# A change to a kernel

A Trainium2 kernel in raw Bass. Each change is traced through the code before it is run; then its result is given, and at the end why.

## The inputs

The reference program's inputs, by name, type and shape:

~~~text
L0_attn_X: float32 [8, 512, 128]
L0_attn_W_in: float32 [128, 4096]
L0_attn_b_in: float32 [4096]
L0_attn_W_out: float32 [1024, 128]
L0_attn_b_out: float32 [128]
L0_ffn_Wr: float32 [48, 128]
L0_ffn_W1: float32 [48, 4, 128, 128]
L0_ffn_b1: float32 [48, 4, 128]
L0_ffn_W2: float32 [48, 4, 128, 32]
L0_ffn_b2: float32 [48, 4, 32]
L1_attn_ln_g: float32 [128]
L1_attn_ln_b: float32 [128]
L1_attn_Wq: float32 [128, 128]
L1_attn_bq: float32 [128]
L1_attn_Wk: float32 [128, 128]
L1_attn_bk: float32 [128]
L1_attn_Wv: float32 [128, 128]
L1_attn_bv: float32 [128]
L1_attn_Wp: float32 [128, 128]
L1_attn_Wo: float32 [128, 128]
L1_attn_bo: float32 [128]
L1_attn_u_bias: float32 [16, 8]
L1_attn_v_bias: float32 [16, 8]
L1_ffn_gate_w: float32 [128, 8]
L1_ffn_w0: float32 [128, 128]
L1_ffn_b0: float32 [128]
L1_ffn_w1: float32 [128, 128]
L1_ffn_b1: float32 [128]
~~~

## The kernel

This version passes the check below. Parts that the changes do not touch are left out, as marked.

~~~python
from collections import deque
from contextlib import ExitStack
import numpy as np
import concourse.bass as bass
from concourse import mybir
ALU = mybir.AluOpType
ACT = mybir.ActivationFunctionType
F32 = mybir.dt.float32
U32 = mybir.dt.uint32
AX_X = mybir.AxisListType.X
P = 128
LN_EPS = 1e-5
POW_EPS = 1e-4
class Line:
    def __init__(self, name, new_sem, in_order=False):
        self.name, self.new_sem, self.in_order, self.last = name, new_sem, in_order, None
        self.queue, self.waited = [], {}
        self.stage("start")
    def stage(self, stage):
        self.sem, self.count = self.new_sem(f"{self.name}_{stage}"), 0
    def wait(self, *tickets):
        for t in tickets:
            if t is None:
                continue
            sem, value = t
            if self.waited.get(sem.name, 0) < value:
                self.waited[sem.name] = value
                self.queue.append(lambda e, s=sem, v=value: e.wait_ge(s, v))
    def do(self, emit, *needs, signal=True):
        self.wait(*needs, self.last if self.in_order else None)
        if not signal:
            self.queue.append(emit)
            return None
        self.count += 1
        sem = self.sem
        self.queue.append(lambda e: emit(e).then_inc(sem, 1))
        self.last = (sem, self.count)
        return self.last
    def dma(self, lane, out, in_, *needs):
        self.wait(*needs)
        lane.total += 16
        self.queue.append(lambda e: e.dma_start(out, in_).then_inc(lane.sem, 16))
        return (lane.sem, lane.total)
    def play(self, engine):
        for step in self.queue:
            step(engine)
class Lane:
    def __init__(self, sem):
        self.sem, self.total = sem, 0
class Machine:
    def __init__(self, nc, ctx):
        self.nc, self.ctx = nc, ctx
        self.pe = Line("pe", self.semaphore)
        self.act = Line("act", self.semaphore)
        self.dve = Line("dve", self.semaphore)
        self.pool = Line("pool", self.semaphore, in_order=True)
        self.sp = Line("sp", self.semaphore)
        self.stage_ctx = None
    def semaphore(self, name):
        return self.ctx.enter_context(self.nc.semaphore(name))
    def lane(self, name):
        return Lane(self.semaphore(name))
    def sb(self, name, shape, dt=F32):
        return self.ctx.enter_context(self.nc.sbuf_tensor(name, shape, dt))
    def stage_sb(self, name, shape, dt=F32):
        return self.stage_ctx.enter_context(self.nc.sbuf_tensor(name, shape, dt))
    def stage(self, name):
        for line in (self.pe, self.act, self.dve, self.pool, self.sp):
            line.stage(name)
    def close_stage(self):
        lines = (self.pe, self.act, self.dve, self.pool)
        last = [(line.sem, line.count) for line in lines if line.count]
        for line in lines + (self.sp,):
            line.wait(*[t for t in last if t[0] is not line.sem])
            line.wait(*[t for t in last if t[0] is line.sem])
    def matmul(self, out, lhsT, rhs, *needs, start=True, stop=True, signal=True):
        return self.pe.do(lambda e: e.matmul(out, lhsT, rhs, start=start, stop=stop), *needs, signal=signal)
    def transpose(self, out, in_, ident, *needs, signal=True):
        return self.pe.do(lambda e: e.transpose(out, in_, ident), *needs, signal=signal)
    def activate(self, out, in_, func, *needs, **kw):
        return self.act.do(lambda e: e.activation(out, in_, func, **kw), *needs)
    def load_table(self, name):
        self.act.do(lambda e: e.preload_act_table_set(name), signal=False)
    def scalar_op(self, line, out, in_, s1, s2, op0, op1, *needs):
        if op1 is None:
            return line.do(lambda e: e.tensor_scalar(out, in_, s1, None, op0), *needs)
        return line.do(lambda e: e.tensor_scalar(out, in_, s1, s2, op0, op1), *needs)
    def tensor_op(self, line, out, a, b, op, *needs):
        return line.do(lambda e: e.tensor_tensor(out, a, b, op), *needs)
    def copy(self, line, out, in_, *needs):
        return line.do(lambda e: e.tensor_copy(out, in_), *needs)
    def memset(self, line, out, value, *needs):
        return line.do(lambda e: e.memset(out, value), *needs)
def make_constants(m):
    k = m.k = {}
    k["ident"], k["ones"] = m.sb("ident", [P, P]), m.sb("ones", [P, P])
    k["eps"] = m.sb("eps_cols", [P, 4])
    a = m.memset(m.pool, k["ident"][:, :], 0.0)
    m.pool.wait(a)
    m.pool.do(lambda e: e.affine_select(out=k["ident"][:, :], in_=k["ident"][:, :], compare_op=ALU.not_equal,
                                        fill=1.0, base=0, pattern=[[-1, P]], channel_multiplier=1))
    m.memset(m.pool, k["ones"][:, :], 1.0)
    m.memset(m.pool, k["eps"][:, 0:1], POW_EPS)
    m.memset(m.pool, k["eps"][:, 1:2], LN_EPS)
    k["ready"] = m.memset(m.pool, k["eps"][:, 2:3], 0.0)
def row_moments(m, x, tmp, n, *needs):
    stats, mv = tmp[0:2]
    for i in range(n):
        t = m.dve.do(lambda e, i=i: e.bn_stats(stats[:, i, :], x[:, i, :]), *needs, *tmp[4])
    m.dve.wait(t)
    for i in range(n):
        t = m.dve.do(lambda e, i=i: e.bn_aggr(mv[:, i, :], stats[:, i, :]))
    return t
def inverse_deviation(m, tmp, n, t):
    _, mv, lg, rstd = tmp[0:4]
    t = m.activate(lg[:, 0:n], mv[:, 0:n, 1], ACT.Ln, t, m.k["ready"], bias=m.k["eps"][:, 1:2])
    return m.activate(rstd[:, 0:n], lg[:, 0:n], ACT.Exp, t, scale=-0.5, bias=m.k["eps"][:, 2:3])
def normalise_rows(m, x, out, tmp, n, t, *needs):
    mv, rstd = tmp[1], tmp[3]
    for i in range(n):
        r = m.scalar_op(m.dve, out[:, i, :], x[:, i, :], mv[:, i, 0:1], rstd[:, i:i + 1],
                        ALU.subtract, ALU.mult, t, *needs)
    tmp[4][:] = [r]
    return r
def ln_buffers(make, name, n):
    return (make(name + "_stats", [P, n, 6]), make(name + "_mv", [P, n, 2]),
            make(name + "_lg", [P, n]), make(name + "_rstd", [P, n]), [])
def distance_attention(m, d, x1):
    B, T, D = d["X"].shape
    H, E = 16, 64
    G = 4
    NG = H // G
    NT = T // P
    sb = m.stage_sb
    k = m.k
    W = sb("a_W_in", [P, 4, H, E])
# ... lines 137 to 140 left out
    bv = sb("a_bv", [P, H, E])
    bo = sb("a_bo", [P, D])
    pick = sb("a_pick", [P, 2, 32])
    X = sb("a_X", [P, 2, NT, D])
    XT = sb("a_XT", [P, T])
    QA = sb("a_QA", [E + 2, 2, G, T])
    KA = sb("a_KA", [E + 2, 2, G, T])
    GT = sb("a_GT", [P, 3, 2, T])
    V = sb("a_V", [P, 2, NT, G, E])
    SQ = sb("a_SQ", [P, 2, 2, T])
    sums_out = sb("a_sums_out", [P, T])
    S = sb("a_S", [P, 2, G, NT, T])
    W2 = sb("a_W2", [P, 2, T])
    WS = sb("a_WS", [P, G, T])
    RR = sb("a_RR", [P, 2, T])
    HT = sb("a_HT", [P, H // 2, T])
# ... lines 157 to 170 left out
    t = m.memset(m.pool, pick[:, :, :], 0.0)
    m.pool.wait(t)
    for odd in range(2):
        half = slice(E * odd, E * odd + E)
# ... lines 175 to 192 left out
    unit_ready, d2_done, w_done, pv_done = {}, {}, {}, {}
# ... lines 194 to 197 left out
    def prj_bank():
        i = turn["prj"]
        turn["prj"] = 1 - i
        return i, prj_ps[:, i, :], prj_free[i]
    def load_x(b):
        if b < B and b > 0:
            t_x[b % 2] = m.sp.dma(l_x[b % 2], X[:, b % 2, :, :], d["X"][b].rearrange("(n p) d -> p n d", p=P),
                                  x_used.get(b - 2))
    def transpose_x(b):
        i, bank, free = prj_bank()
        for n in range(NT):
            t = m.transpose(bank[:, n * P:(n + 1) * P], X[:, b % 2, n, :], k["ident"][:, :], t_x[b % 2], free,
                            k["ready"], signal=n == NT - 1)
        xT_ready[b] = m.copy(m.dve, XT[:, :], bank, t, xT_used.get(b - 1))
        prj_free[i] = xT_ready[b]
# ... lines 213 to 216 left out
        for part in parts:
# ... lines 218 to 240 left out
        i, bank, free = prj_bank()
        for part in range(2):
# ... lines 243 to 247 left out
        for part, dst in ((0, QA), (1, KA)):
# ... lines 249 to 258 left out
        for half in range(2):
# ... lines 260 to 271 left out
        for half in range(2):
# ... lines 273 to 289 left out
    def weights(u, h):
        s = u % 2
        flat = S[:, s, h, :, :].rearrange("p n t -> p (n t)")
        t = m.activate(flat, flat, ACT.Ln, d2_done[u, h], k["ready"], bias=k["eps"][:, 0:1])
        w_done[u, h] = m.activate(flat, flat, ACT.Exp, t, scale=-2.0, bias=k["eps"][:, 2:3])
    def sum_tiles(u, h):
        s = u % 2
        m.tensor_op(m.pool, W2[:, :, :], S[:, s, h, 0:2, :], S[:, s, h, 2:4, :], ALU.add, w_done[u, h])
        ws_done[u, h] = m.tensor_op(m.pool, WS[:, h, :], W2[:, 0, :], W2[:, 1, :], ALU.add, ws_used[h])
# ... lines 299 to 308 left out
        pv_done[u] = t
        for odd, h in enumerate(heads):
# ... lines 311 to 317 left out
    def divide_pair(u, pr):
        v, c = to_divide[u, pr]
        a = m.activate(RR[:, pr, :], pv_ps[:, 1, :], ACT.Ln, c, rr_used[pr], bias=k["eps"][:, 0:1])
        pv_free[1] = a
        inverse[u, pr] = m.activate(RR[:, pr, :], RR[:, pr, :], ACT.Exp, a, scale=-1.0, bias=k["eps"][:, 2:3])
    def normalise_pair(u, pr):
        ht = HT[:, 2 * (u % NG) + pr, :]
        rr_used[pr] = ht_ready[0] = m.tensor_op(m.dve, ht, ht, RR[:, pr, :], ALU.mult, inverse[u, pr],
                                                to_divide[u, pr][0])
    to_divide, gate_ready, inverse = {}, {}, {}
    rr_used, ht_ready, ws_used, ws_done = [None, None], [None], [None] * G, {}
    def finish_batch(b):
        Y = X[:, b % 2]
        for n in range(NT):
            t_xb = m.tensor_op(m.pool, Y[:, n, :], Y[:, n, :], bo[:, :], ALU.add, t_b, t_x[b % 2], xT_ready[b])
        i, bank, free = prj_bank()
# ... lines 334 to 341 left out
    def normalise_batch(b):
        o = x1[:, b * NT:(b + 1) * NT, :]
        r = x_used[b] = normalise_rows(m, X[:, b % 2], o, tmp, NT, inverse_deviation(m, tmp, NT, moments[0]))
        load_x(b + 2)
        rows = slice(b * T, (b + 1) * T)
        m.sp.dma(out_lane[0], m.x1_dram[rows, :].rearrange("(n p) d -> p n d", p=P), o, r)
        m.sp.dma(out_lane[1], m.acc_dram[0][rows, :].rearrange("(n p) d -> p n d", p=P), o, r)
# ... lines 349 to 357 left out
        now, before, after = u < units, 0 < u <= units, u + 1 < units
# ... lines 359 to 400 left out
def route(m, d, x1):
    E, D = d["Wr"].shape
    T = x1.shape[1] * P
    C = int(1.5 * T / E)
    HALF = T // 2
    k, sb = m.k, m.stage_sb
# ... lines 407 to 410 left out
    L = sb("r_L", [P, HALF])
# ... lines 412 to 426 left out
    lane = m.lane("r_l")
# ... lines 428 to 435 left out
        bank = ps[0][:, q % 2, :]
# ... lines 437 to 476 left out
NACC = 4
def experts(m, d, beside):
    E, NS, D, M = d["W1"].shape
    K = d["W2"].shape[3]
    k, sb = m.k, m.stage_sb
    NB = 8
# ... lines 483 to 495 left out
    half = E * NS // 2
# ... lines 497 to 502 left out
    def load_weights(e):
        i = e % NB
        m.sp.wait(w_used.get(e - NB))
        m.sp.dma(l_w[i], W1[:, i, :, :], d["W1"][e].rearrange("s d m -> d s m"))
        m.sp.dma(l_w[i], W2[:, i, :, :], d["W2"][e].rearrange("s m k -> m s k"))
        t_w[e] = m.sp.dma(l_w[i], b2[:, i, :], d["b2"][e].rearrange("(a s) k -> a (s k)", a=1))
    def gather(e):
        i = e % NB
        m.pool.wait(m.routed, *m.x1_stored, xg_used.get(e - NB))
        lane = l_g[i]
        lane.total += 16
        m.pool.queue.append(lambda g, e=e, i=i, lane=lane: g.indirect_dma_start(
            xg[:, i, :], None, m.x1_dram[:, :], bass.IndirectOffsetOnAxis(m.token[:, e:e + 1], 0)).then_inc(lane.sem, 16))
        t_g[e] = (lane.sem, lane.total)
    evac = {}
    ps_free = {}
    def transpose_in(e):
        i = e % NB
        bank = m.ps[0][:, e % 2, 0:P]
        t = m.transpose(bank, xg[:, i, :], k["ident"][:, :], t_g[e], ps_free.get(("x", e % 2)), t_b1T)
        xg_used[e] = t
        v = m.copy(m.dve, xgT[:, i, :], bank, t, w_used.get(e - NB))
        ps_free["x", e % 2] = v
        evac[e] = v
    def hidden(e):
        i = e % NB
        bank = m.ps[1][:, e % 2, :]
        for s in range(NS):
            t = m.matmul(bank[:, s * P:(s + 1) * P], W1[:, i, s, :], xgT[:, i, :], t_w[e], evac[e],
                         ps_free.get(("h", e % 2)), signal=s == NS - 1)
        for s in range(NS):
            a = m.activate(hT[:, i, s, :], bank[:, s * P:(s + 1) * P], ACT.Gelu, t, t_b1T, w_used.get(e - NB),
                           bias=b1T[:, e * NS + s:e * NS + s + 1])
        ps_free["h", e % 2] = a
        return a
    def output(e, a):
        i, j = e % NB, e % NACC
        bank = m.ps[2][:, e % 2, 0:NS * K]
# ... lines 541 to 546 left out
        v = m.scalar_op(m.dve, y[:, j, :], bank, m.share[:, e:e + 1], None, ALU.mult, None, t, m.share_ready,
                        y_sent.get(e - NACC))
        ps_free["y", e % 2] = v
        lane = l_s[j]
        m.pool.wait(v, y_sent.get(e - NACC), *m.x1_stored, m.zeroed)
        lane.total += 16
        m.pool.queue.append(lambda g, e=e, j=j, lane=lane: g.indirect_dma_start(
            m.acc_dram[j][:, :], bass.IndirectOffsetOnAxis(m.token[:, e:e + 1], 0), y[:, j, :], None,
            compute_op=ALU.add).then_inc(lane.sem, 16))
        y_sent[e] = (lane.sem, lane.total)
    act_done = {}
    for e in range(NB - 1):
        load_weights(e)
    yield
    for e in range(NB - 1):
        gather(e)
    transpose_in(0)
    for e in range(E + 1):
# ... lines 565 to 573 left out
        if e == NB:
            beside()
    m.scattered = [y_sent[e] for e in range(E - NACC, E)]
    yield
class Joiner:
    def __init__(self, m, x2):
        self.m, self.x2 = m, x2
        sb = m.stage_sb
        self.A = sb("j_A", [P, 1, NACC, 4, P])
        self.tmp = ln_buffers(sb, "j_ln", 4)
        self.lane = m.lane("j_l")
        self.used, self.ready = None, {}
    def steps(self, b, x2_free=None):
        m, NT = self.m, 4
        a = self.A[:, 0]
        m.pool.wait(*m.scattered, self.used)
        for j in range(NACC):
            t = m.pool.dma(self.lane, a[:, j], m.acc_dram[j][b * NT * P:(b + 1) * NT * P, :]
                           .rearrange("(n p) d -> p n d", p=P))
        yield
        u = m.tensor_op(m.dve, a[:, 0], a[:, 0], a[:, 1], ALU.add, t)
        v = m.tensor_op(m.dve, a[:, 2], a[:, 2], a[:, 3], ALU.add)
        t = m.tensor_op(m.dve, a[:, 0], a[:, 0], a[:, 2], ALU.add, u, v)
        t = row_moments(m, a[:, 0], self.tmp, NT, t)
        yield
        t = inverse_deviation(m, self.tmp, NT, t)
        self.used = self.ready[b] = normalise_rows(m, a[:, 0], self.x2[:, b % 3], self.tmp, NT, t, x2_free)
        yield
def relative_attention(m, d, dffn, out, x1):
    B, T, D, H = 8, 512, 128, 16
    DH = D // H
    NT = T // P
    HB = H // 2
    SCALE = float(DH) ** -0.5
    LEFT = [(0, 0, 3), (1, 3, 2), (2, 5, 1)]
    RIGHT = [(0, 0), (1, 1), (2, 2), (0, 3), (1, 4), (0, 5)]
    ROWS = 6 * DH
    BF16 = mybir.dt.bfloat16
    k, sb = m.k, m.stage_sb
    Wq, Wk, Wp, Wv, Wo = (sb("c_" + n, [P, D]) for n in ("Wq", "Wk", "Wp", "Wv", "Wo"))
    rows = sb("c_rows", [1, 6, D])
    cols = sb("c_cols", [P, 6])
    bv, bo = sb("c_bv", [P, D]), sb("c_bo", [P, D])
    peT = sb("c_peT", [P, T])
    PART = sb("c_PART", [P, 3, 3, T], BF16)
    RES = sb("c_RES", [P, 2, T])
    QU = sb("c_QU", [P, 2, HB, T], BF16)
    QV = sb("c_QV", [P, 2, HB, T], BF16)
    KR = sb("c_KR", [P, 2, HB // 2, T], BF16)
    PR = sb("c_PR", [P, H // 2, T], BF16)
    V = sb("c_V", [P, 2, NT, H, 32])
    fold = sb("c_fold", [P, DH + 1])
    ffn = GatedLayers(m, dffn, out)
    u_ps = [m.ps[0][:, 0, :], m.ps[0][:, 1, :]]
    c_ps = [m.ps[1][:, 0, :], m.ps[1][:, 1, :]]
    t_ps = m.ps[2]
    o_ps, j_ps = m.ps[3][:, 0, :], m.ps[3][:, 1, :]
    n_view = j_ps[:, 0:NT * (DH + 1)].rearrange("p (n c) -> p n c", n=NT)
    l_in = m.lane("c_l_in")
    for tile, name in ((Wq, "Wq"), (Wk, "Wk"), (Wp, "Wp"), (Wv, "Wv"), (Wo, "Wo")):
        m.sp.dma(l_in, tile[:, :], d[name])
    for n, name in enumerate(("bq", "bk", None, None, "ln_g", "ln_b")):
        if name:
            m.sp.dma(l_in, rows[:, n, :], d[name].rearrange("(a e) -> a e", a=1))
    m.sp.dma(l_in, rows[:, 2, :], d["u_bias"].rearrange("(a h) e -> a (h e)", a=1))
    m.sp.dma(l_in, rows[:, 3, :], d["v_bias"].rearrange("(a h) e -> a (h e)", a=1))
    m.sp.dma(l_in, bv[:, :], d["bv"].rearrange("(a e) -> a e", a=1).broadcast_to([P, D]))
    m.sp.dma(l_in, bo[:, :], d["bo"].rearrange("(a e) -> a e", a=1).broadcast_to([P, D]))
    t_in = m.sp.dma(l_in, peT[:, :], d["peT"])
    m.memset(m.pool, QU[:, :, :, :], 0.0)
    m.memset(m.pool, QV[:, :, :, :], 0.0)
    m.memset(m.pool, KR[:, :, :, :], 0.0)
    m.memset(m.pool, PR[:, :, :], 0.0)
    m.memset(m.pool, V[:, :, :, :, DH + 1:32], 0.0)
    m.memset(m.pool, V[:, :, :, :, DH:DH + 1], 1.0)
    m.memset(m.pool, fold[:, :], 0.0)
    for q in range(4):
        z = m.pool.do(lambda e, q=q: e.affine_select(
            out=fold[:, :], in_=fold[:, :], compare_op=ALU.not_equal, fill=1.0, base=-32 * q,
            pattern=[[-1, DH + 1]], channel_multiplier=1))
    yield
    m.tensor_op(m.dve, rows[:, 2, :], rows[:, 0, :], rows[:, 2, :], ALU.add, t_in)
    t = m.tensor_op(m.dve, rows[:, 3, :], rows[:, 0, :], rows[:, 3, :], ALU.add)
    for n, src in enumerate((2, 3, 1, 4, 5)):
        c = m.matmul(j_ps[:, n:n + 1], rows[:, src, :], k["ones"][0:1, 0:1], t, m.share_ready)
    cols_ready = m.copy(m.dve, cols[:, 0:5], j_ps[:, 0:5], c)
    ffn.turn_weights(o_ps)
    st = {"j": cols_ready, "t": None, "u": [None, None], "c": [None, None], "o": None, "ot": None}
    part_sent = [None]
    stack_lane = m.lane("c_l_parts")
    stack_used = {}
    def split(n, bank, bias, t):
        hi = m.activate(PART[:, n, 0, :], bank, ACT.Identity, t, cols_ready, part_sent[0], bias=bias)
        m.dve.wait(hi, split_used[n % 2])
        left = m.dve.do(lambda e: e.scalar_tensor_tensor(RES[:, n % 2, :], bank, bias, PART[:, n, 0, :],
                                                        ALU.add, ALU.subtract), t)
        mid = m.activate(PART[:, n, 1, :], RES[:, n % 2, :], ACT.Copy, left)
        low = m.tensor_op(m.dve, PART[:, n, 2, :], RES[:, n % 2, :], PART[:, n, 1, :], ALU.subtract, mid)
        split_used[n % 2] = low
        return left, low
    split_used = [None, None]
    def stack_rows(n):
        return m.stack_dram[n].rearrange("(h j e) t -> j h e t", j=6, e=DH)
    def send_parts(n, left, *needs):
        for j, part in enumerate((0, 0, 0, 1, 1, 2) if left else (0, 1, 2, 0, 1, 0)):
            t = m.pool.dma(stack_lane, stack_rows(n)[j], PART[:, n, part, :], *needs)
        return t
    def stack_half(n, half, odd):
        v = m.stack_dram[n].rearrange("(q o r) t -> o r q t", o=2, r=ROWS)[odd]
        return v[:, half * (HB // 2):(half + 1) * (HB // 2), :]
    t = m.matmul(j_ps, Wp[:, :], peT[:, :], t_in, st["j"])
    m.memset(m.dve, cols[:, 5:6], 0.0)
    m.act.wait((m.dve.sem, m.dve.count))
    m.dve.wait((m.dve.sem, m.dve.count))
    left, low = split(2, j_ps, cols[:, 5:6], t)
    st["j"] = left
    part_sent[0] = t = send_parts(2, False, low)
    for odd in range(2):
        v = m.stack_dram[2].rearrange("(q o r) t -> o r q t", o=2, r=ROWS)[odd]
        t = m.pool.dma(stack_lane, PR[64 * odd:64 * odd + ROWS, :, :], v, t, z)
        pr_loaded = t
    sent_read = [t]
    yield
    sb = m.stage_sb
    x2 = sb("c_x2", [P, 3, NT, D])
    joiner = Joiner(m, x2)
    XN = sb("c_XN", [P, NT, D])
    XNT = sb("c_XNT", [P, T])
    NU, NK = 2, 3
    U = sb("c_U", [P, NU, NT, T + 1])
    SK = sb("c_SK", [P, NK, NT, T])
    TS = x1.rearrange("p (s n r) d -> p s n (r d)", s=2, n=NT)
    MX = sb("c_MX", [P, 2, NT])
    EX = sb("c_EX", [P, 2, NT, T])
    OT = sb("c_OT", [P, T])
    RS = sb("c_RS", [P, NT])
    HD = sb("c_HD", [P, NT, H, DH])
    HDT = sb("c_HDT", [P, T])
    Y = sb("c_Y", [P, NT, D])
    tmp = ln_buffers(sb, "c_ln", NT)
    tmp2 = ln_buffers(sb, "c_ln2", NT)
    ffn.place_buffers()
    z = m.memset(m.pool, U[:, :, :, 0:1], 0.0)
    l_store = [m.lane(f"c_l_store{i}") for i in range(NU)]
    l_fetch = [m.lane(f"c_l_fetch{i}") for i in range(NK)]
    l_stack = [m.lane(f"c_l_stack{i}") for i in range(2)]
    stored, fetched, sk_used = {}, {}, {}
    ts_ready, ts_used, ex_ready, pv_done, hd_used = {}, {}, {}, {}, [None]
    stacks, sent, v_ready, users = {}, {}, {}, {}
    def prepare(b):
        x = x2[:, b % 3]
        t = row_moments(m, x, tmp, NT, joiner.ready[b])
        yield
        t = inverse_deviation(m, tmp, NT, t)
        r = normalise_rows(m, x, XN, tmp, NT, t, st.get("xn"))
        yield
        for n in range(NT):
            t = m.transpose(j_ps[:, n * P:(n + 1) * P], XN[:, n, :], k["ident"][:, :], r, st["j"], signal=n == NT - 1)
        st["xn"] = t
        xt = m.scalar_op(m.dve, XNT[:, :], j_ps, cols[:, 3:4], cols[:, 4:5], ALU.mult, ALU.add, t, cols_ready,
                         st.get("xnt"))
        st["j"] = xt
        yield
        t = m.matmul(j_ps, Wq[:, :], XNT[:, :], xt, st["j"])
        _, low = split(0, j_ps, cols[:, 0:1], t)
        st["j"], low = split(1, j_ps, cols[:, 1:2], t)
        send_parts(0, True, low, sent_read[0])
        yield
        send_parts(1, True, low)
        yield
        t = m.matmul(j_ps, Wk[:, :], XNT[:, :], st["j"])
        st["j"], low = split(2, j_ps, cols[:, 2:3], t)
        sent[b] = part_sent[0] = send_parts(2, False, low)
        yield
        for n in range(NT):
            t = m.matmul(j_ps[:, n * P:(n + 1) * P], XNT[:, n * P:(n + 1) * P], Wv[:, :], st["j"])
        st["xnt"] = t
        for n in range(NT):
            v = m.tensor_op(m.dve, V[:, b % 2, n, :, 0:DH], j_ps[:, n * P:(n + 1) * P].rearrange("p (h e) -> p h e", h=H),
                            bv[:, :].rearrange("p (h e) -> p h e", h=H), ALU.add, t, users.get((b - 2, "pv")), z)
        st["j"] = v_ready[b] = v
        yield
    def load_stacks(c):
        b, half = divmod(c, 2)
        i = c % 2
        used = [stack_used.get((c - 2, kind)) for kind in ("pos", "content")]
        for odd in range(2):
            rs = slice(64 * odd, 64 * odd + ROWS)
            for tile, n, step in ((QV, 1, 2), (QU, 0, 2), (KR, 2, 1)):
                dst = tile[rs, i, odd:HB:2, :] if step == 2 else tile[rs, i, :, :]
                t = m.pool.dma(l_stack[i], dst, stack_half(n, half, odd), sent[b], z, *used)
        stacks[c] = t
        if half:
            m.pool.wait(stacks[c - 1])
            sent_read[0] = t
    def positions(w, n):
        b, h = divmod(w, H)
        c, g = w // HB, h % HB
        i, j2, j = w % NU, w % NK, n % 2
        t = m.matmul(u_ps[j], QV[:, c % 2, g, n * P:(n + 1) * P], PR[:, h // 2, :], stacks[c], pr_loaded, st["u"][j])
        a = st["u"][j] = m.activate(U[:, i, n, 1:T + 1], u_ps[j], ACT.Copy, t, z, stored.get(w - NU))
        if n == NT - 1:
            stack_used[c, "pos"] = t
            stored[w] = m.act.dma(l_store[i], m.shift_dram[j2].rearrange("(n p) c -> p n c", p=P), U[:, i, :, :], a,
                                 fetched.get(w - NK))
    def fetch(w):
        j2 = w % NK
        flat = m.shift_dram[j2].rearrange("a c -> (a c)")[T:T + T * T]
        fetched[w] = m.sp.dma(l_fetch[j2], SK[:, j2, :, :], flat.rearrange("(n p c) -> p n c", p=P, c=T), stored[w],
                              sk_used.get(w - NK))
    def scores(w, n):
        b, h = divmod(w, H)
        c, g = w // HB, h % HB
        i, s, j = w % NK, w % 2, n % 2
        t = m.matmul(c_ps[j], QU[:, c % 2, g, n * P:(n + 1) * P], KR[:, c % 2, g // 2, :], stacks[c], st["c"][j])
        m.dve.wait(t, fetched[w], ts_used.get(w - 2))
        v = st["c"][j] = m.dve.do(lambda e: e.tensor_tensor_reduce(
            TS[:, s, n, :], c_ps[j], SK[:, i, n, :], 1.0, -3.0e38, ALU.add, ALU.max, MX[:, s, n:n + 1]))
        stack_used[c, "content"] = t
        sk_used[w] = v
    def less_max(w):
        s = w % 2
        for n in range(NT):
            v = m.scalar_op(m.dve, TS[:, s, n, :], TS[:, s, n, :], MX[:, s, n:n + 1], None, ALU.subtract, None,
                            sk_used[w])
        ts_ready[w] = v
    def turn_exp(w, half):
        s = w % 2
        for c in range(2):
            jb = 2 * half + c
            for n in range(NT):
                t = m.transpose(t_ps[:, c, n * P:(n + 1) * P], TS[:, s, n, jb * P:(jb + 1) * P], k["ident"][:, :],
                                ts_ready[w], st["t"], signal=n == NT - 1)
        a = m.activate(EX[:, s, 2 * half:2 * half + 2, :], t_ps[:, :, :], ACT.Exp, t, pv_done.get(w - 2),
                       scale=SCALE, bias=k["eps"][:, 2:3])
        st["t"] = a
        ts_used[w] = t
        ex_ready[w] = a
    def apply(w):
        b, h = divmod(w, H)
        for jb in range(NT):
            t = m.matmul(o_ps[32 * jb:32 * jb + 32, :], V[:, b % 2, jb, h, :], EX[:, w % 2, jb, :], ex_ready[w],
                         v_ready[b], st["o"])
        pv_done[w] = users[b, "pv"] = t
        ot_ready[w] = st["o"] = m.copy(m.dve, OT[:, :], o_ps, t, st["ot"])
    def fold_apply(w):
        b, h = divmod(w, H)
        for n in range(NT):
            t = m.matmul(n_view[:, n, :], OT[:, n * P:(n + 1) * P], fold[:, :], ot_ready[w], st["j"])
        st["ot"] = t
        v = m.dve.do(lambda e: e.reciprocal(RS[:, :], n_view[:, :, DH]), t)
        t = m.tensor_op(m.dve, HD[:, :, h, :], n_view[:, :, 0:DH], RS[:, :].unsqueeze(2).broadcast_to([P, NT, DH]),
                        ALU.mult, v, hd_used[0])
        st["j"] = t
        if h == H - 1:
            rest = finish(b, t)
            next(rest)
            tasks.append(rest)
    ot_ready = {}
    def finish(b, hd_ready):
        x = x2[:, b % 3]
        for n in range(NT):
            xb = m.tensor_op(m.pool, Y[:, n, :], x[:, n, :], bo[:, :], ALU.add, joiner.ready[b], t_in, st.get("y"))
            t = m.transpose(j_ps[:, n * P:(n + 1) * P], HD[:, n, :, :].rearrange("p h e -> p (h e)"),
                            k["ident"][:, :], hd_ready, st["j"], signal=n == NT - 1)
        x2_used[b] = xb
        hd_used[0] = t
        st["j"] = v = m.copy(m.dve, HDT[:, :], j_ps, t, st.get("hdt"))
        yield
        for n in range(NT):
            t = m.matmul(j_ps[:, n * P:(n + 1) * P], HDT[:, n * P:(n + 1) * P], Wo[:, :], v, st["j"])
        st["hdt"] = t
        st["j"] = v = m.tensor_op(m.dve, Y[:, :, :], j_ps.rearrange("p (n c) -> p n c", n=NT), Y[:, :, :],
                                  ALU.add, t, xb)
        t = row_moments(m, Y, tmp2, NT, v)
        yield
        t = inverse_deviation(m, tmp2, NT, t)
        st["y"] = normalise_rows(m, Y, ffn.x3, tmp2, NT, t, ffn.x3_used)
        yield
        yield from ffn.steps(b, st, j_ps, st["y"])
    x2_used = {}
    tasks = deque()
    def run_pieces(count):
        while tasks and count:
            if next(tasks[0], "end") == "end":
                tasks.popleft()
            else:
                count -= 1
    W = B * H
    LEAD = 3
    m.load_table("natural_log_exp_and_others")
    tasks.extend([joiner.steps(0), prepare(0)])
    run_pieces(-1)
    load_stacks(0)
    for step in range(W + LEAD + 3):
        new, now, turned, applied = step, step - LEAD, step - LEAD - 1, step - LEAD - 2
        b = new // H
        if new < W and new % H == LEAD:
            load_stacks(2 * b + 1)
        if new % H == LEAD + 1 and b + 1 < B:
            tasks.extend([joiner.steps(b + 1, x2_used.get(b - 2)), prepare(b + 1)])
        if new % H == H - 2 and b + 1 < B:
            while b + 1 not in v_ready:
                run_pieces(1)
            load_stacks(2 * b + 2)
        if 0 < step <= W:
            fetch(step - 1)
        for half in range(2):
            for n in (2 * half, 2 * half + 1):
                if new < W:
                    positions(new, n)
                if 0 <= now < W:
                    scores(now, n)
            if 0 <= turned < W:
                turn_exp(turned, half)
            if half == 0 and 0 <= applied < W:
                apply(applied)
        if 0 <= now < W:
            less_max(now)
        if 0 <= applied < W:
            fold_apply(applied)
        run_pieces(2)
    run_pieces(-1)
class GatedLayers:
    def __init__(self, m, d, out):
        self.m, self.out = m, out
        D, E = d["gate_w"].shape
        self.D, self.E, self.NT = D, E, 4
        sb = m.stage_sb
        self.raw = raw = sb("f_raw", [P, 2, D])
        self.WT = sb("f_WT", [P, 2 * D + E])
        self.bb = sb("f_bb", [P, 2 * D])
        lane = m.lane("f_l")
        m.sp.dma(lane, raw[:, 0, :], d["w0"])
        m.sp.dma(lane, raw[:, 1, :], d["w1"])
        m.sp.dma(lane, self.WT[:, 2 * D:2 * D + E], d["gate_w"])
        m.sp.dma(lane, self.bb[:, 0:D], d["b0"].rearrange("(a e) -> a e", a=1).broadcast_to([P, D]))
        self.loaded = m.sp.dma(lane, self.bb[:, D:2 * D], d["b1"].rearrange("(a e) -> a e", a=1).broadcast_to([P, D]))
    def turn_weights(self, bank):
        m, D = self.m, self.D
        for n in range(2):
            t = m.transpose(bank[:, n * P:(n + 1) * P], self.raw[:, n, :], m.k["ident"][:, :], self.loaded)
        self.ready = m.copy(m.dve, self.WT[:, 0:2 * D], bank[:, 0:2 * D], t)
    def place_buffers(self):
        m, D, E, NT = self.m, self.D, self.E, self.NT
        sb = m.stage_sb
# ... lines 920 to 929 left out
        self.l_out = m.lane("f_l_out")
        self.sent = self.lg_used = self.xt_used = None
    def steps(self, b, st, bank, x3_ready):
        m, D, E, NT, k = self.m, self.D, self.E, self.NT, self.m.k
        x3, LG, PRE, Y, coef, red, cmp = self.x3, self.LG, self.PRE, self.Y, self.coef, self.red, self.cmp
        for n in range(NT):
            t = m.transpose(bank[:, n * P:(n + 1) * P], x3[:, n, :], k["ident"][:, :], x3_ready, st["j"],
                            signal=n == NT - 1)
        st["j"] = xt = m.copy(m.dve, self.XT[:, :, :], bank.rearrange("p (n c) -> p n c", n=NT), t, self.xt_used)
        yield
        for n in range(NT):
            ps = bank[:, 0:2 * D + E]
            t = m.matmul(ps, self.XT[:, n, :], self.WT[:, :], xt, self.ready, st["j"])
            m.copy(m.dve, LG[:, n, :], ps[:, 2 * D:2 * D + E], t)
            st["j"] = pre = m.tensor_op(m.dve, PRE[:, n, :], ps[:, 0:2 * D], self.bb[:, :], ALU.add)
            yield
        self.xt_used = t
        def over_experts(col):
            return col.unsqueeze(2).broadcast_to([P, NT, E])
        t = m.dve.do(lambda e: e.tensor_reduce(red[:, :], LG[:, :, :], AX_X, ALU.max), pre)
        lg = m.tensor_op(m.dve, LG[:, :, :], LG[:, :, :], over_experts(red[:, :]), ALU.subtract, t)
        yield
        ex = m.activate(LG[:, :, :], LG[:, :, :], ACT.Exp, lg, bias=k["eps"][:, 2:3])
        a = m.activate(PRE[:, :, :], PRE[:, :, :], ACT.Silu, pre)
        m.load_table("natural_log_exp_and_others")
        yield
        t = m.dve.do(lambda e: e.tensor_reduce(red[:, :], LG[:, :, :], AX_X, ALU.add), ex)
        t = m.dve.do(lambda e: e.reciprocal(self.inv[:, :], red[:, :]), t)
        t = m.tensor_op(m.dve, LG[:, :, :], LG[:, :, :], over_experts(self.inv[:, :]), ALU.mult, t)
        r = m.dve.do(lambda e: e.tensor_reduce(red[:, :], LG[:, :, 1:E], AX_X, ALU.max), t)
        m.tensor_op(m.dve, cmp[:, :, 2:E], LG[:, :, 2:E], LG[:, :, 1:2].broadcast_to([P, NT, E - 2]), ALU.is_gt)
        t = m.tensor_op(m.dve, cmp[:, :, 1], LG[:, :, 0], LG[:, :, 1], ALU.is_ge)
        u = m.tensor_op(m.dve, self.m0[:, :], LG[:, :, 0], red[:, :], ALU.is_ge, r)
        t = m.dve.do(lambda e: e.tensor_reduce(self.rank[:, :], cmp[:, :, 1:E], AX_X, ALU.add), t)
        m.tensor_op(m.dve, coef[:, 0, :], LG[:, :, 0], self.m0[:, :], ALU.mult, u)
        t = m.scalar_op(m.dve, self.m1[:, :], self.rank[:, :], 1.0, None, ALU.is_equal, None, t)
        c = m.tensor_op(m.dve, coef[:, 1, :], LG[:, :, 1], self.m1[:, :], ALU.mult, t)
        yield
        for n in range(NT):
            t = m.scalar_op(m.dve, Y[:, n, :], PRE[:, n, 0:D], coef[:, 0, n:n + 1], None, ALU.mult, None, a, c)
        m.dve.wait(t)
        for n in range(NT):
            t = m.dve.do(lambda e, n=n: e.scalar_tensor_tensor(Y[:, n, :], PRE[:, n, D:2 * D], coef[:, 1, n:n + 1],
                                                              Y[:, n, :], ALU.mult, ALU.add))
        t = self.x3_used = m.tensor_op(m.dve, Y[:, :, :], Y[:, :, :], x3[:, :, :], ALU.add, t)
        yield
        t = row_moments(m, Y, self.tmp, NT, t)
        yield
        t = inverse_deviation(m, self.tmp, NT, t)
        r = normalise_rows(m, Y, self.O, self.tmp, NT, t, self.sent)
        self.sent = m.sp.dma(self.l_out, self.out[b].rearrange("(n p) d -> p n d", p=P), self.O[:, :, :], r)
        m.final = self.sent
        yield
def two_layers_kernel(nc, ins, out):
    B, T, D = ins["L0_attn_X"].shape
    rows = B * T
    NTT = rows // P
    def part(prefix):
        return {n[len(prefix):]: ap for n, ap in ins.items() if n.startswith(prefix)}
    with ExitStack() as ctx:
        m = Machine(nc, ctx)
        m.ps = [ctx.enter_context(nc.psum_tensor(f"ps{i}", [P, 2, 512], F32)) for i in range(4)]
        m.x1_dram = nc.dram_tensor("x1_dram", (rows, D), F32, kind="Internal").ap()
        m.acc_dram = [nc.dram_tensor(f"acc_dram{j}", (rows, D), F32, kind="Internal").ap() for j in range(NACC)]
        m.shift_dram = [nc.dram_tensor(f"shift_dram{j}", (T, T + 1), F32, kind="Internal").ap() for j in range(3)]
        m.stack_dram = [nc.dram_tensor(f"stack_dram{j}", (16 * 48, T), mybir.dt.bfloat16, kind="Internal").ap()
# ... lines 996 to 1003 left out
        for j in range(1, NACC):
            for q in range(NTT // 4):
                m.zeroed = m.sp.dma(l_zero, m.acc_dram[j][q * 4 * P:(q + 1) * 4 * P, :]
                                    .rearrange("(p n) d -> p n d", p=P),
                                    zeros[:, :].unsqueeze(1).broadcast_to([P, 4, D]), z)
        with ExitStack() as m.stage_ctx:
            m.stage("dist")
            distance_attention(m, part("L0_attn_"), x1)
            m.close_stage()
        with ExitStack() as m.stage_ctx:
            m.stage("route")
            relative = relative_attention(m, dict(part("L1_attn_"), peT=ins["peT"]), part("L1_ffn_"), out, x1)
            next(relative)
            layer_ctx = m.stage_ctx
            with ExitStack() as m.stage_ctx:
                experts_run = experts(m, part("L0_ffn_"), lambda: next(relative))
                next(experts_run)
                route(m, part("L0_ffn_"), x1)
# ... lines 1022 to 1026 left out
            next(relative, None)
            m.sp.wait(m.final)
        with nc.Block() as block:
            block.sync(lambda e: m.sp.play(e))
# ... lines 1031 to 1034 left out
_INS = ["L0_attn_X", "L0_attn_W_in", "L0_attn_b_in", "L0_attn_W_out", "L0_attn_b_out", "L0_ffn_Wr", "L0_ffn_W1",
# ... lines 1036 to 1038 left out
def position_table(length, width):
    pos = np.arange(length, dtype=np.float32)[:, None]
    div = np.exp(np.arange(0, width, 2, dtype=np.float32) * np.float32(-np.log(10000.0) / width)).astype(np.float32)
    ang = (pos * div).astype(np.float32)
    pe = np.stack([np.sin(ang), np.cos(ang)], axis=-1).reshape(length, width).astype(np.float32)
    return np.ascontiguousarray(pe.T)
def kernel(**inputs):
# ... lines 1046 to 1049 left out
    for name in _INS:
        a = np.ascontiguousarray(inputs[name])
        arrays[f"in_{name}"] = a
        args[name] = nc.dram_tensor(f"in_{name}", a.shape, mybir.dt.from_np(a.dtype), kind="ExternalInput").ap()
# ... lines 1054 to 1056 left out
    args["peT"] = nc.dram_tensor("in_peT", peT.shape, F32, kind="ExternalInput").ap()
    out = nc.dram_tensor("out", shape, F32, kind="ExternalOutput").ap()
# ... lines 1059 to 1062 left out
~~~

## The check

Each version is built for the chip and then run in the instruction-level simulator with its race detector on. The run must end, and the outputs must be finite and agree with the reference within bounds. A version can fail by a data race, a semaphore race, a deadlock, NaN or inf, wrong values, a read of memory that it has not written, or a refusal by the build. The simulator fills memory that was never written with NaN and refuses most reads of bytes that still belong to an earlier tile.

## Change 1, to the kernel above

~~~diff
--- before.py
+++ after.py
@@ -586,10 +586,10 @@
     def steps(self, b, x2_free=None):
         m, NT = self.m, 4
         a = self.A[:, 0]
-        m.pool.wait(*m.scattered, self.used)
+        m.sp.wait(*m.scattered, self.used)
         for j in range(NACC):
-            t = m.pool.dma(self.lane, a[:, j], m.acc_dram[j][b * NT * P:(b + 1) * NT * P, :]
-                           .rearrange("(n p) d -> p n d", p=P))
+            t = m.sp.dma(self.lane, a[:, j], m.acc_dram[j][b * NT * P:(b + 1) * NT * P, :]
+                         .rearrange("(n p) d -> p n d", p=P))
         yield
         u = m.tensor_op(m.dve, a[:, 0], a[:, 0], a[:, 1], ALU.add, t)
         v = m.tensor_op(m.dve, a[:, 2], a[:, 2], a[:, 3], ALU.add)
@@ -597,8 +597,8 @@
         t = row_moments(m, a[:, 0], self.tmp, NT, t)
         yield
         t = inverse_deviation(m, self.tmp, NT, t)
+        yield
         self.used = self.ready[b] = normalise_rows(m, a[:, 0], self.x2[:, b % 3], self.tmp, NT, t, x2_free)
-        yield
 def relative_attention(m, d, dffn, out, x1):
     B, T, D, H = 8, 512, 128, 16
     DH = D // H
@@ -616,7 +616,7 @@
     bv, bo = sb("c_bv", [P, D]), sb("c_bo", [P, D])
     peT = sb("c_peT", [P, T])
     PART = sb("c_PART", [P, 3, 3, T], BF16)
-    RES = sb("c_RES", [P, 2, T])
+    RES = sb("c_RES", [P, 3, T])
     QU = sb("c_QU", [P, 2, HB, T], BF16)
     QV = sb("c_QV", [P, 2, HB, T], BF16)
     KR = sb("c_KR", [P, 2, HB // 2, T], BF16)
@@ -659,25 +659,26 @@
     cols_ready = m.copy(m.dve, cols[:, 0:5], j_ps[:, 0:5], c)
     ffn.turn_weights(o_ps)
     st = {"j": cols_ready, "t": None, "u": [None, None], "c": [None, None], "o": None, "ot": None}
-    part_sent = [None]
     stack_lane = m.lane("c_l_parts")
     stack_used = {}
-    def split(n, bank, bias, t):
-        hi = m.activate(PART[:, n, 0, :], bank, ACT.Identity, t, cols_ready, part_sent[0], bias=bias)
-        m.dve.wait(hi, split_used[n % 2])
-        left = m.dve.do(lambda e: e.scalar_tensor_tensor(RES[:, n % 2, :], bank, bias, PART[:, n, 0, :],
-                                                        ALU.add, ALU.subtract), t)
-        mid = m.activate(PART[:, n, 1, :], RES[:, n % 2, :], ACT.Copy, left)
-        low = m.tensor_op(m.dve, PART[:, n, 2, :], RES[:, n % 2, :], PART[:, n, 1, :], ALU.subtract, mid)
-        split_used[n % 2] = low
-        return left, low
-    split_used = [None, None]
+    def split_high(n, bank, bias, t):
+        hi = m.activate(PART[:, n, 0, :], bank, ACT.Identity, t, cols_ready, part_sent[n], bias=bias)
+        m.dve.wait(hi, split_used[n])
+        left[n] = m.dve.do(lambda e: e.scalar_tensor_tensor(RES[:, n, :], bank, bias, PART[:, n, 0, :],
+                                                            ALU.add, ALU.subtract), t)
+        return left[n]
+    def split_middle(n):
+        middle[n] = m.activate(PART[:, n, 1, :], RES[:, n, :], ACT.Copy, left[n])
+    def split_low(n):
+        low[n] = split_used[n] = m.tensor_op(m.dve, PART[:, n, 2, :], RES[:, n, :], PART[:, n, 1, :], ALU.subtract,
+                                             middle[n])
+    left, middle, low, split_used, part_sent = ([None] * 3 for _ in range(5))
     def stack_rows(n):
         return m.stack_dram[n].rearrange("(h j e) t -> j h e t", j=6, e=DH)
-    def send_parts(n, left, *needs):
-        for j, part in enumerate((0, 0, 0, 1, 1, 2) if left else (0, 1, 2, 0, 1, 0)):
-            t = m.pool.dma(stack_lane, stack_rows(n)[j], PART[:, n, part, :], *needs)
-        return t
+    def send_parts(n):
+        for j, part in enumerate((0, 1, 2, 0, 1, 0) if n == 2 else (0, 0, 0, 1, 1, 2)):
+            part_sent[n] = m.sp.dma(stack_lane, stack_rows(n)[j], PART[:, n, part, :], low[n], sent_read[0])
+        return part_sent[n]
     def stack_half(n, half, odd):
         v = m.stack_dram[n].rearrange("(q o r) t -> o r q t", o=2, r=ROWS)[odd]
         return v[:, half * (HB // 2):(half + 1) * (HB // 2), :]
@@ -685,14 +686,16 @@
     m.memset(m.dve, cols[:, 5:6], 0.0)
     m.act.wait((m.dve.sem, m.dve.count))
     m.dve.wait((m.dve.sem, m.dve.count))
-    left, low = split(2, j_ps, cols[:, 5:6], t)
-    st["j"] = left
-    part_sent[0] = t = send_parts(2, False, low)
+    st["j"] = split_high(2, j_ps, cols[:, 5:6], t)
+    split_middle(2)
+    split_low(2)
+    sent_read = [None]
+    t = send_parts(2)
     for odd in range(2):
         v = m.stack_dram[2].rearrange("(q o r) t -> o r q t", o=2, r=ROWS)[odd]
-        t = m.pool.dma(stack_lane, PR[64 * odd:64 * odd + ROWS, :, :], v, t, z)
+        t = m.sp.dma(stack_lane, PR[64 * odd:64 * odd + ROWS, :, :], v, t, z)
         pr_loaded = t
-    sent_read = [t]
+    sent_read[0] = t
     yield
     sb = m.stage_sb
     x2 = sb("c_x2", [P, 3, NT, D])
@@ -707,7 +710,7 @@
     EX = sb("c_EX", [P, 2, NT, T])
     OT = sb("c_OT", [P, T])
     RS = sb("c_RS", [P, NT])
-    HD = sb("c_HD", [P, NT, H, DH])
+    HD = sb("c_HD", [P, 2, NT, H, DH])
     HDT = sb("c_HDT", [P, T])
     Y = sb("c_Y", [P, NT, D])
     tmp = ln_buffers(sb, "c_ln", NT)
@@ -718,40 +721,47 @@
     l_fetch = [m.lane(f"c_l_fetch{i}") for i in range(NK)]
     l_stack = [m.lane(f"c_l_stack{i}") for i in range(2)]
     stored, fetched, sk_used = {}, {}, {}
-    ts_ready, ts_used, ex_ready, pv_done, hd_used = {}, {}, {}, {}, [None]
+    ts_ready, ts_used, ex_ready, pv_done, hd_used = {}, {}, {}, {}, [None, None]
     stacks, sent, v_ready, users = {}, {}, {}, {}
     def prepare(b):
         x = x2[:, b % 3]
         t = row_moments(m, x, tmp, NT, joiner.ready[b])
         yield
         t = inverse_deviation(m, tmp, NT, t)
+        yield
         r = normalise_rows(m, x, XN, tmp, NT, t, st.get("xn"))
         yield
         for n in range(NT):
             t = m.transpose(j_ps[:, n * P:(n + 1) * P], XN[:, n, :], k["ident"][:, :], r, st["j"], signal=n == NT - 1)
         st["xn"] = t
-        xt = m.scalar_op(m.dve, XNT[:, :], j_ps, cols[:, 3:4], cols[:, 4:5], ALU.mult, ALU.add, t, cols_ready,
-                         st.get("xnt"))
-        st["j"] = xt
+        st["j"] = xt = m.scalar_op(m.dve, XNT[:, :], j_ps, cols[:, 3:4], cols[:, 4:5], ALU.mult, ALU.add, t, cols_ready,
+                                   st.get("xnt"))
         yield
         t = m.matmul(j_ps, Wq[:, :], XNT[:, :], xt, st["j"])
-        _, low = split(0, j_ps, cols[:, 0:1], t)
-        st["j"], low = split(1, j_ps, cols[:, 1:2], t)
-        send_parts(0, True, low, sent_read[0])
-        yield
-        send_parts(1, True, low)
-        yield
-        t = m.matmul(j_ps, Wk[:, :], XNT[:, :], st["j"])
-        st["j"], low = split(2, j_ps, cols[:, 2:3], t)
-        sent[b] = part_sent[0] = send_parts(2, False, low)
-        yield
-        for n in range(NT):
-            t = m.matmul(j_ps[:, n * P:(n + 1) * P], XNT[:, n * P:(n + 1) * P], Wv[:, :], st["j"])
+        split_high(0, j_ps, cols[:, 0:1], t)
+        st["j"] = split_high(1, j_ps, cols[:, 1:2], t)
+        yield
+        t = m.matmul(j_ps, Wk[:, :], XNT[:, :], xt, st["j"])
+        st["j"] = split_high(2, j_ps, cols[:, 2:3], t)
+        for n in range(2):
+            split_middle(n)
+        yield
+        for n in range(2):
+            split_low(n)
+        split_middle(2)
+        yield
+        send_parts(0)
+        send_parts(1)
+        split_low(2)
+        for n in range(NT):
+            t = m.matmul(j_ps[:, n * P:(n + 1) * P], XNT[:, n * P:(n + 1) * P], Wv[:, :], st["j"], signal=n == NT - 1)
         st["xnt"] = t
-        for n in range(NT):
-            v = m.tensor_op(m.dve, V[:, b % 2, n, :, 0:DH], j_ps[:, n * P:(n + 1) * P].rearrange("p (h e) -> p h e", h=H),
-                            bv[:, :].rearrange("p (h e) -> p h e", h=H), ALU.add, t, users.get((b - 2, "pv")), z)
-        st["j"] = v_ready[b] = v
+        st["j"] = v_ready[b] = m.tensor_op(
+            m.dve, V[:, b % 2, :, :, 0:DH], j_ps.rearrange("p (n h e) -> p n h e", n=NT, h=H),
+            bv[:, :].rearrange("p (h e) -> p h e", h=H).unsqueeze(1).broadcast_to([P, NT, H, DH]), ALU.add, t,
+            users.get((b - 2, "pv")), z)
+        yield
+        sent[b] = send_parts(2)
         yield
     def load_stacks(c):
         b, half = divmod(c, 2)
@@ -761,10 +771,9 @@
             rs = slice(64 * odd, 64 * odd + ROWS)
             for tile, n, step in ((QV, 1, 2), (QU, 0, 2), (KR, 2, 1)):
                 dst = tile[rs, i, odd:HB:2, :] if step == 2 else tile[rs, i, :, :]
-                t = m.pool.dma(l_stack[i], dst, stack_half(n, half, odd), sent[b], z, *used)
+                t = m.sp.dma(l_stack[i], dst, stack_half(n, half, odd), sent[b], z, *used)
         stacks[c] = t
         if half:
-            m.pool.wait(stacks[c - 1])
             sent_read[0] = t
     def positions(w, n):
         b, h = divmod(w, H)
@@ -793,17 +802,15 @@
         sk_used[w] = v
     def less_max(w):
         s = w % 2
-        for n in range(NT):
-            v = m.scalar_op(m.dve, TS[:, s, n, :], TS[:, s, n, :], MX[:, s, n:n + 1], None, ALU.subtract, None,
-                            sk_used[w])
-        ts_ready[w] = v
+        ts_ready[w] = [m.scalar_op(m.pool if n == NT - 1 else m.dve, TS[:, s, n, :], TS[:, s, n, :], MX[:, s, n:n + 1],
+                                   None, ALU.subtract, None, sk_used[w]) for n in range(NT)]
     def turn_exp(w, half):
         s = w % 2
         for c in range(2):
             jb = 2 * half + c
             for n in range(NT):
                 t = m.transpose(t_ps[:, c, n * P:(n + 1) * P], TS[:, s, n, jb * P:(jb + 1) * P], k["ident"][:, :],
-                                ts_ready[w], st["t"], signal=n == NT - 1)
+                                *ts_ready[w], st["t"], signal=n == NT - 1)
         a = m.activate(EX[:, s, 2 * half:2 * half + 2, :], t_ps[:, :, :], ACT.Exp, t, pv_done.get(w - 2),
                        scale=SCALE, bias=k["eps"][:, 2:3])
         st["t"] = a
@@ -822,22 +829,20 @@
             t = m.matmul(n_view[:, n, :], OT[:, n * P:(n + 1) * P], fold[:, :], ot_ready[w], st["j"])
         st["ot"] = t
         v = m.dve.do(lambda e: e.reciprocal(RS[:, :], n_view[:, :, DH]), t)
-        t = m.tensor_op(m.dve, HD[:, :, h, :], n_view[:, :, 0:DH], RS[:, :].unsqueeze(2).broadcast_to([P, NT, DH]),
-                        ALU.mult, v, hd_used[0])
+        t = m.tensor_op(m.dve, HD[:, b % 2, :, h, :], n_view[:, :, 0:DH], RS[:, :].unsqueeze(2).broadcast_to([P, NT, DH]),
+                        ALU.mult, v, hd_used[b % 2])
         st["j"] = t
         if h == H - 1:
-            rest = finish(b, t)
-            next(rest)
-            tasks.append(rest)
+            endings.append(finish(b, t))
     ot_ready = {}
     def finish(b, hd_ready):
         x = x2[:, b % 3]
         for n in range(NT):
             xb = m.tensor_op(m.pool, Y[:, n, :], x[:, n, :], bo[:, :], ALU.add, joiner.ready[b], t_in, st.get("y"))
-            t = m.transpose(j_ps[:, n * P:(n + 1) * P], HD[:, n, :, :].rearrange("p h e -> p (h e)"),
+            t = m.transpose(j_ps[:, n * P:(n + 1) * P], HD[:, b % 2, n, :, :].rearrange("p h e -> p (h e)"),
                             k["ident"][:, :], hd_ready, st["j"], signal=n == NT - 1)
         x2_used[b] = xb
-        hd_used[0] = t
+        hd_used[b % 2] = t
         st["j"] = v = m.copy(m.dve, HDT[:, :], j_ps, t, st.get("hdt"))
         yield
         for n in range(NT):
@@ -848,33 +853,34 @@
         t = row_moments(m, Y, tmp2, NT, v)
         yield
         t = inverse_deviation(m, tmp2, NT, t)
+        yield
         st["y"] = normalise_rows(m, Y, ffn.x3, tmp2, NT, t, ffn.x3_used)
         yield
         yield from ffn.steps(b, st, j_ps, st["y"])
     x2_used = {}
-    tasks = deque()
-    def run_pieces(count):
-        while tasks and count:
-            if next(tasks[0], "end") == "end":
-                tasks.popleft()
-            else:
-                count -= 1
+    beginnings, endings = deque(), deque()
+    def run_piece(tasks):
+        while tasks:
+            if next(tasks[0], "end") != "end":
+                return
+            tasks.popleft()
     W = B * H
     LEAD = 3
     m.load_table("natural_log_exp_and_others")
-    tasks.extend([joiner.steps(0), prepare(0)])
-    run_pieces(-1)
+    beginnings.extend([joiner.steps(0), prepare(0)])
+    while beginnings:
+        run_piece(beginnings)
     load_stacks(0)
     for step in range(W + LEAD + 3):
         new, now, turned, applied = step, step - LEAD, step - LEAD - 1, step - LEAD - 2
         b = new // H
         if new < W and new % H == LEAD:
             load_stacks(2 * b + 1)
-        if new % H == LEAD + 1 and b + 1 < B:
-            tasks.extend([joiner.steps(b + 1, x2_used.get(b - 2)), prepare(b + 1)])
+        if new % H == 0 and b + 1 < B:
+            beginnings.extend([joiner.steps(b + 1, x2_used.get(b - 2)), prepare(b + 1)])
         if new % H == H - 2 and b + 1 < B:
-            while b + 1 not in v_ready:
-                run_pieces(1)
+            while beginnings:
+                run_piece(beginnings)
             load_stacks(2 * b + 2)
         if 0 < step <= W:
             fetch(step - 1)
@@ -884,6 +890,7 @@
                     positions(new, n)
                 if 0 <= now < W:
                     scores(now, n)
+            run_piece(endings if half else beginnings)
             if 0 <= turned < W:
                 turn_exp(turned, half)
             if half == 0 and 0 <= applied < W:
@@ -892,8 +899,8 @@
             less_max(now)
         if 0 <= applied < W:
             fold_apply(applied)
-        run_pieces(2)
-    run_pieces(-1)
+    while endings:
+        run_piece(endings)
 class GatedLayers:
     def __init__(self, m, d, out):
         self.m, self.out = m, out
@@ -950,6 +957,7 @@
         lg = m.tensor_op(m.dve, LG[:, :, :], LG[:, :, :], over_experts(red[:, :]), ALU.subtract, t)
         yield
         ex = m.activate(LG[:, :, :], LG[:, :, :], ACT.Exp, lg, bias=k["eps"][:, 2:3])
+        yield
         a = m.activate(PRE[:, :, :], PRE[:, :, :], ACT.Silu, pre)
         m.load_table("natural_log_exp_and_others")
         yield
@@ -976,6 +984,7 @@
         t = row_moments(m, Y, self.tmp, NT, t)
         yield
         t = inverse_deviation(m, self.tmp, NT, t)
+        yield
         r = normalise_rows(m, Y, self.O, self.tmp, NT, t, self.sent)
         self.sent = m.sp.dma(self.l_out, self.out[b].rearrange("(n p) d -> p n d", p=P), self.O[:, :, :], r)
         m.final = self.sent
~~~

### Trace

1. Hunks, in order.
   - `Joiner.steps`: loads of `acc_dram` move from Pool to SP; a yield moves before `normalise_rows`.
   - `RES`: two slots become three (+2048 B per partition).
   - `split` becomes `split_high/middle/low`, with per-n `part_sent`, `split_used`, `left`, `middle`, `low`.
   - `send_parts` and the `PR` loads move to SP, and `send_parts` waits `sent_read[0]`.
   - `HD` gains a `b % 2` axis (+2048 B); `hd_used` gets two entries.
   - `prepare` is recut; V becomes one four-tile add.
   - `load_stacks` moves to SP; `m.pool.wait(stacks[c - 1])` goes.
   - `less_max` puts n=3 on Pool; `ts_ready` is a list.
   - `finish` starts lazily from `endings`; `beginnings` starts at `new % H == 0`; one piece per half step.
   - Two FFN yields are added.

2. Can SP's longer queue deadlock? Every wait takes a ticket returned by an earlier emission, and each queue plays in emission order. Example: `load_stacks(2b+1)` at step 16b+3 waits the content matmul of w=16b-1, emitted at step 16b+2. Its bank needs DVE scores whose `fetch(16b-1)` was put on SP at step 16b. No ticket points forward, so emission order is always a legal execution order.

3. Where do the pieces land? For batch b+1, the joiner takes steps 16b+0..2. At +3 it normalises, ends, and `run_piece` falls through to prepare's moments. Then: inverse +4, XN +5, XNT +6, highs 0 and 1 at +7, high 2 at +8, lows 0 and 1 at +9, sends 0 and 1 plus V at +10, send 2 at +11, end at +12. `load_stacks(2b+2)` at +14 finds `sent[b+1]` and an empty deque.

4. Does the removed `m.pool.wait(stacks[c - 1])` expose `stack_dram`? Half 1 is covered: `sent_read[0]` is set at +3 and SP waits on it at +10. Half 0 has no direct SP wait. SP does wait `low[n]`, which waits `middle[n]` on ACT; ACT had earlier played copies of `positions(16b)`, each waiting a PE matmul that waited `stacks[2b]`. That chain completes half 0's reads first. For batch 0, `sent_read[0]` is the second PR load, and it waits the first.

5. Is a wait on the shared `stack_lane` ambiguous? Setup: six sends reach 96; the PR loads wait 96 and then 112, so the total is 128. Batch 0 sends reach 224, 320 and 416. ACT waits `part_sent[0]`=224 in prepare(1) at step 7, when lane increments from sends 1 and 2 could in principle mix. SP waited 416 before `load_stacks(0)`, and ACT already passed `positions(0)`, which depends on that load. New sends need `low`, hence ACT's middle, queued after all three of ACT's `part_sent` waits. No increment is pending at any of these waits.

6. Reuse of `PART` and `RES`: `hi` waits `part_sent[n]`; `middle[n]` follows on ACT; `left` waits `hi` and `split_used[n]`; `low` waits `middle`. Each n owns a RES slot. All five lists exist before the first `split_high`, and `sent_read = [None]` before the first `send_parts`. `send_parts(2)` runs one piece after `split_low(2)`.

7. Who shares PSUM bank `j_ps`? Each piece leaves `st["j"]` at its last reader, and the Wk matmul waits `left[1]`, which also covers `left[0]` on DVE's in-order queue. Inside the piece at +7, though, ACT plays `hi0` then `hi1`, while DVE's `left0` waits only `hi0`. `hi1` needs `t, cols_ready, part_sent[1]`, not `left[0]`. So ACT's read for `hi1` and DVE's read for `left0` can overlap in one bank. The old `split` had `mid` wait `left` before the next `hi`. The Trainium skill's PSUM page counts ScalarE-read against VectorE-read on one bank and quadrant as a collision on hardware. As memory accesses they are two reads, so no value depends on their order. Whether the simulator's bank check counts two reads is not shown; this stays the open risk.

8. V add: output free dims are (n, h, e), input `j_ps` is viewed likewise, and `bv` is broadcast over n; that is three free dims, and one PSUM input. It waits `users[(b-2,"pv")]`, final by step 16(b-1)+4, while the add is emitted at +10. The single signalled last V matmul covers the other three, since the TensorE page states matmuls complete in order.

9. Pool in `less_max`: `TS` and `MX` are SBUF, so GpSimd may touch both. It waits `sk_used[w]`, DVE's last score reduction. The transposes wait every ticket in `*ts_ready[w]`. The rewrite of `TS` and `MX` by scores w+2 waits `ts_used[w]`, the PE transposes that followed Pool. The Pool write is therefore ordered on both sides.

10. Do lazy endings reuse a buffer too soon? A finish yields 17 times (4 own, 13 in the FFN), against 16 steps per batch, so finish(b) starts at step 21+17b. HD of parity b is rewritten from step 16b+37, later than that for all b up to 7. `x2_used.get(b)` is read when joiner b+3 is queued at step 16b+32; for b=4 that is 96 against 89. `Y` waits `st["y"]`, set in the fourth piece of the previous finish. The final `while endings` drains the rest.

11. Joiner on SP: `m.scattered` holds the last ticket of all four scatter lanes, and the scatters followed `x1_stored` and `zeroed` on Pool. `self.used` is set before the next joiner begins. Moving the last yield leaves `ready[b]` set before prepare reads it.

12. FFN yields: the Silu and its table reload stay in one piece, so other pieces' Ln/Exp never meet the Silu table. `PRE` is stable between pieces, because FFN steps run one at a time.

13. Space grows by 4096 B. The printed long-lived tiles come to about 92,764 B in the first group (taking the gate width as 8), 86,576 B in the second, and about 18,400 B for `x1`, constants and small routing tiles. `place_buffers` is partly left out; `x3`, `XT`, `PRE`, `Y`, `O` and small tiles suggest about 12,800 B. Near 210,500 B stands against the usable space of about 212,800 B: close, but under. `experts` and `route` are partly left out, so their stage cannot be summed.

14. Weighing: the DRAM, semaphore and buffer orders close by lines. The riskiest new access whose order is closed is the SP overwrite of `stack_dram` without the old wait; `sent[b]`, `sent_read[0]` and the ACT chain behind `low[n]` close it. What remains is the overlapped pair of reads of `j_ps`, then the narrow space margin. The forecast is a pass, with a bank conflict as the leading alternative.

Verdict before the run: it passes the check (chance of passing: 60 in 100).

### Result

The version failed with a data race.

~~~text
PsumBankConflict: PSUM bank conflict (core 0): DVE READ(ps3) and the earlier Activation READ(ps3) both use PSUM bank 7, partitions 0-31, and nothing orders them: the earlier instruction is Activation instruction #729 and engine DVE is only synchronized with Activation instructions through #728.
Prior Instruction I-4615 : ACT Activation out=[dt.bfloat16@c_PART_set+1536:[[4608, 128], [1, 512]]] in=[dt.float32@ps3_set+512:[[1024, 128], [1, 512]], dt.float32@c_cols_set+1:[[6, 128], [1, 1]], 1, 0] func=ActivationFunctionType.Identity  update:S[act_rel]++1
Current Instruction I-9325 : DVE TensorScalarPtr wait:S[pe_rel]>=2 out=[dt.float32@c_RES_set:[[1536, 128], [1, 512]]] in=[dt.float32@ps3_set+512:[[1024, 128], [1, 512]], dt.float32@c_cols_set:[[6, 128], [1, 1]], dt.bfloat16@c_PART_set:[[4608, 128], [1, 512]]] op0=AluOpType.add reverse0=False op1=AluOpType.subtract reverse1=False apply_transpose=False is_tensor_scalar_addr=False is_scalar_tensor_tensor=True is_tensor_tensor_scan=False negate_second_output=False  update:S[dve_rel]++1
~~~

## Trying a fix

Step 7 left this open: Activation #729 is `hi1`, reading `ps3_set+512` into `c_PART_set+1536` with `c_cols_set+1`; the DVE instruction is `left0`, writing `c_RES_set`, and it knows Activation only through #728, which is `hi0`. The repair must make `hi1` wait for `left[0]`.

~~~diff
--- before.py
+++ after.py
@@ -663,5 +663,5 @@
     stack_used = {}
     def split_high(n, bank, bias, t):
-        hi = m.activate(PART[:, n, 0, :], bank, ACT.Identity, t, cols_ready, part_sent[n], bias=bias)
+        hi = m.activate(PART[:, n, 0, :], bank, ACT.Identity, t, cols_ready, part_sent[n], st["j"], bias=bias)
         m.dve.wait(hi, split_used[n])
         left[n] = m.dve.do(lambda e: e.scalar_tensor_tensor(RES[:, n, :], bank, bias, PART[:, n, 0, :],
@@ -739,5 +739,5 @@
         yield
         t = m.matmul(j_ps, Wq[:, :], XNT[:, :], xt, st["j"])
-        split_high(0, j_ps, cols[:, 0:1], t)
+        st["j"] = split_high(0, j_ps, cols[:, 0:1], t)
         st["j"] = split_high(1, j_ps, cols[:, 1:2], t)
         yield
~~~

`hi1` now waits `left0`, which waits `hi0`, so the two engines take turns on bank 7. The other calls wait an earlier `st["j"]` that their matmul already followed. No ticket points forward and no space is added. The wait in batch 0 stopped the run early, so a later fault may be hidden: the shared `stack_lane` counts, or the narrow space in a left-out part. The printed orders favour a pass. Chance of passing: 80 in 100.

The patched version passed the check.

The run confirms that `hi1` after `left0` removes the reported conflict, and that nothing hidden behind it fails the check; the patched version was not run on a chip. The patch cures the fault: it orders those two reads and leaves the pieces as the change cut them. "The wait in batch 0 stopped the run early" is false: the missing wait did. "The repair must make `hi1` wait for `left[0]`" is too strict: making `left[0]` wait for `hi1` would also keep those two reads apart. No printed line shows a second place to mend.

## Why change 1 failed

The deciding rule is in the Trainium skill's PSUM page: two engines may not access one bank and quadrant at the same time, reads against reads included. Before the change, `mid` stood between two `hi` reads on ACT and waited `left`. That page measured colliding readers getting wrong data and status 1004, so a run of the failing version on a chip would likely return wrong data if the two overlap in time (not run).

The trace in hindsight. Step 7 found the exact pair, then let it go: "As memory accesses they are two reads, so no value depends on their order." The PSUM page it cited says colliding reads mostly return wrong data, ScalarE against VectorE reads included. "Whether the simulator's bank check counts two reads is not shown" was therefore no ground for step 14's pass, and the check does count them.

The old code gave the warning that step 7 itself quoted. The change moved `split_middle` into a later piece, so its wait on `left` no longer stands before the second `hi`. The patched version puts a wait there through `st["j"]`.

Step 10's schedule holds: `finish` yields 4 times before `ffn.steps` and 13 times in it. The 18th call only ends the generator, and `run_piece` goes on at once to the next ending, which is already queued, so the spacing is 17 steps.

To carry over. When a fused step that reads one PSUM bank from ScalarE and VectorE is split into pieces, list each pair of reads by the two engines on the same bank and quadrant and find the wait that orders them. A read against a read still needs one there.
